# A change to a kernel

A Trainium2 kernel in raw Bass. Each change is traced through the code before it is run; then its result is given, and at the end why.

## The inputs

The reference program's inputs, by name, type and shape:

~~~text
L0_attn_x: float32 [1, 1024, 256]
L0_attn_W_c: float32 [256, 64]
L0_attn_W_cp: float32 [256, 192]
L0_attn_W_qc: float32 [192, 2048]
L0_attn_W_qr: float32 [192, 1024]
L0_attn_W_kc: float32 [64, 2048]
L0_attn_W_kr: float32 [256, 64]
L0_attn_W_v: float32 [64, 2048]
L0_attn_W_o: float32 [2048, 256]
L0_attn_W_idx: float32 [256, 1024]
L0_attn_W_gate: float32 [256, 8]
L0_attn_W_sq: float32 [128, 128]
L0_attn_W_sk: float32 [128, 128]
L0_attn_W_sv: float32 [128, 128]
L0_attn_W_iout: float32 [128, 256]
L0_ffn_gate_w: float32 [8, 256]
L0_ffn_expert_w: float32 [8, 256, 256]
L0_ffn_expert_b: float32 [8, 256]
~~~

## The kernel

This version passes the check below. Parts that the changes do not touch are left out, as marked.

~~~python
import numpy as np
import concourse.bass as bass
from concourse import mybir
from contextlib import ExitStack
F32 = mybir.dt.float32
BF16 = mybir.dt.bfloat16
U32 = mybir.dt.uint32
ALU = mybir.AluOpType
ACT = mybir.ActivationFunctionType
AX = mybir.AxisListType
P = 128
T, D = 1024, 256
NT, KD = T // P, D // P
E, O = 8, 256
CHUNKS = E // 2
NH, DK, DR, DV = 16, 128, 64, 128
KV, QL = 64, 192
QK = QL // 2
PAIRS = NH // 2
IH, ID, TOPK = 8, 128, 8
SEL = IH * TOPK
GT = 4
SCALE = 1.0 / float(np.sqrt(DK + DR))
EPS = 1e-5
MASKED = -1e30
BANK = 512
class Ring:
    def __init__(self, banks, full, free, order):
        self.banks, self.full, self.free = banks, full, free
        self.at = {key: i for i, key in enumerate(order)}
        self.n = len(order)
    def use(self, key):
        i = self.at[key]
        b = i % len(self.banks)
        return self.banks[b], self.full[b], self.free[b], i // len(self.banks)
UNITS = 2 * NT
LAG = 2
Q_LAG = 5
Q_LATE = (UNITS - Q_LAG) // 2 + 1
Q_SLOTS = 4
R_AT = {1: 6, 0: 14}
PV_AT = {1: 3, 0: 12}
Y_ORDER = [("y", 0, t, c) for t in range(NT) for c in range(CHUNKS)] \
    + [("absorb_k", i) for i in range(4)] + [("absorb_v", i) for i in range(4)] \
    + [("index_gate", i) for i in range(2)] + [("latent_kv", i) for i in range(2)] \
    + [("latent_q", i) for i in range(4)]
Y_TAIL = [("project", t) for t in range(NT)] \
    + [("y", 1, t, c) for t in range(NT) for c in range(CHUNKS)]
T_ORDER = [("xnT", 0, i) for i in range(4)] + [("wT", 0, i) for i in range(2)] \
    + [("xnT", 1, i) for i in range(4)] + [("keysT", i) for i in range(2)] \
    + [("queryT", j) for j in range(Q_LATE)]
M_ORDER = [("gate", 0)] + [("io_row",), ("io_all",)] + [("query", j) for j in range(NT)]
C_ORDER = [("bias", 0, i) for i in range(4)] \
    + [(s,) for s in ("onehot", "rows", "selected", "sqkv", "sscores", "smean", "sout", "io")]
def tiles_of(v):
    return v // 2 + 1
def chunks_of(v):
    return (tiles_of(v) + GT - 1) // GT
def loop_items():
    items = []
    for u in range(UNITS):
        v = (u - LAG) % UNITS
        items += [(u, "probsT", (v, c), u < LAG) for c in range(chunks_of(v))]
        if u % 2 == 1:
            j = (u - Q_LAG) // 2 % NT
            items.append((u, "queryT", (j,), False))
        for group, at in R_AT.items():
            if at == u:
                items.append((u, "sumsT", (group,), group == 1))
    return items
LOOP_ITEMS = loop_items()
assert len(LOOP_ITEMS) % 2 == 0
def turn_items(g, pair_count=PAIRS):
    first, last = isinstance(g, int) and g == 0, isinstance(g, int) and g == pair_count - 1
    base = len(T_ORDER)
    before = [len([i for i in range(base) if i % 2 == b]) for b in range(2)]
    missing = [len([1 for n, it in enumerate(LOOP_ITEMS) if it[3] and (base + n) % 2 == b]) for b in range(2)]
    count, out = [0, 0], {u: [] for u in range(UNITS)}
    for n, (u, kind, args, needs_earlier) in enumerate(LOOP_ITEMS):
        if first and needs_earlier:
            continue
        if last and kind == "queryT" and args[0] < Q_LATE:
            continue
        b = (base + n) % 2
        start = before[b] if first else before[b] - missing[b] + g * (len(LOOP_ITEMS) // 2)
        out[u].append((kind, args, b, start + count[b]))
        count[b] += 1
    return out
def turn_tail():
    last = turn_items(PAIRS - 1)
    seen = [0, 0]
    for items in last.values():
        for _, _, b, prior in items:
            seen[b] = prior + 1
    order = [("probsT", v, c) for v in (UNITS - 2, UNITS - 1) for c in range(chunks_of(v))] \
        + [("sumsT", 1)] + [("xnT", 2, i) for i in range(4)] + [("wT", 1, i) for i in range(2)]
    out = {}
    for i, key in enumerate(order):
        out[key] = (i % 2, seen[i % 2])
        seen[i % 2] += 1
    return out
def build(nc, a, out):
    ctx = ExitStack()
    with ctx:
        def sb(name, shape, dt=F32):
            return ctx.enter_context(nc.sbuf_tensor(name, shape, dt))
        def sem(name):
            return ctx.enter_context(nc.semaphore(name))
        x = sb("x", [P, NT, D])
        wexp = sb("wexp", [P, CHUNKS, KD, 2 * O])
        wgate = sb("wgate", [P, KD, E])
        bexp = sb("bexp", [E, O])
        wts = sb("wts", [P, NT, E])
        wT = sb("wT", [E, T])
        stats = sb("stats", [P, NT, 6])
        mv = sb("mv", [P, NT, 2])
        varE = sb("varE", [P, NT])
        sd = sb("sd", [P, NT])
        rs0 = sb("rs0", [P, NT])
        rstd = sb("rstd", [P, NT])
        logits = sb("logits", [P, NT, E])
        top = sb("top", [P, NT, 8])
        topi = sb("topi", [P, NT, 8], U32)
        topf = sb("topf", [P, NT, 2])
        gap = sb("gap", [P, NT])
        egap = sb("egap", [P, NT])
        w1 = sb("w1", [P, NT])
        w2 = sb("w2", [P, NT])
        hot = sb("hot", [P, 2, NT, E])
        iota8 = sb("iota8", [P, NT, E])
        wq = sb("wq", [QK, 2, NH, P])
        wcp = sb("wcp", [P, KD, QL])
        wkv = sb("wkv", [P, KD, P])
        widx_gate = sb("widx_gate", [P, KD, IH])
        cpT = sb("cpT", [QK, 2, T])
        kf = sb("kf", [P, NT, P])
        keysT = sb("keysT", [P, T])
        qtok = sb("qtok", [P, Q_SLOTS, 2, P])
        ropeA = sb("ropeA", [P, 4, DR])
        ropeB = sb("ropeB", [P, 4, DR])
        cosT = sb("cosT", [P, NT, DR])
        sinT = sb("sinT", [P, NT, DR])
        qT = sb("qT", [P, 2, T])
        probs = sb("probs", [P, 4, T])
        xn = probs[:, 0:2, :].rearrange("p a (t n) -> p (a t) n", n=D)
        xnT = probs[:, 2:4, :]
        pT0 = sb("pT0", [P, 2, GT, BANK])
        pT1 = sb("pT1", [P, 2, NT, BANK])
        ctxT = sb("ctxT", [P, PAIRS, T])
        absV = sb("absV", [P, PAIRS, O])
        negmax = sb("negmax", [P, 4])
        sums = sb("sums", [P, 2, GT, 2])
        rsum = sb("rsum", [P, 2, GT, 2])
        rwide = sb("rwide", [P, GT, 2, 64])
        rT = sb("rT", [P, 2, BANK])
        ident = sb("ident", [P, P])
        identb = sb("identb", [P, P], BF16)
        causal = sb("causal", [P, P], BF16)
        ones = sb("ones", [P, P])
        iorow = sb("iorow", [1, O])
        early1 = pT1[:, :, :, :].rearrange("p h k n -> p (h k n)")
        wo = early1[:, 0:4096].rearrange("p (h n) -> p h n", h=NH)
        wvT = early1[:, 4096:5120].rearrange("p (h n) -> p h n", h=NH)
        wkcT = early1[:, 5120:6144].rearrange("p (h n) -> p h n", h=NH)
        wosum = early1[:, 6144:8192].rearrange("p (h n) -> p h n", h=IH)
        early0 = pT0[:, :, :, :].rearrange("p h k n -> p (h k n)")
        wqcT = early0[:, 0:3072].rearrange("p (h n) -> p h n", h=NH)
        ws3 = early0[:, 3072:3584].rearrange("p (w n) -> p w n", w=4)
        early2 = ctxT[:, :, :].rearrange("p g n -> p (g n)")
        widx = early2[:, 0:2048].rearrange("p (k n) -> p k n", k=KD)
        iotaT = early2[0:SEL, 2048:3072]
        hotT = early2[0:SEL, 3072:4096]
        onehot = early2[:, 4096:4608].rearrange("p (t s) -> p t s", t=NT)
        gT = early2[0:IH, 4608:5632]
        rowsT = early2[:, 5632:5760].rearrange("p (k s) -> p k s", k=KD)
        selT = early2[:, 5760:5824]
        sqkT = early2[:, 5824:5952].rearrange("p (w s) -> p w s", w=2)
        sv = early2[0:SEL, 5952:6080]
        blockmask = early2[0:SEL, 6080:6144]
        groups = early2[0:SEL, 6144:6152]
        ssc = early2[0:SEL, 6152:6216]
        sp_ = early2[0:SEL, 6216:6280]
        smean = early2[0:SEL, 6280:6288]
        soutT = early2[:, 6288:6296]
        ioT = early2[:, 6296:6304]
        gtop = early2[0:IH, 6304:6312]
        gidx = early2[0:IH, 6312:6320].bitcast(U32)
        gidf = early2[0:IH, 6320:6328]
        idxp = early2[0:SEL, 6328:6329]
        snm = early2[0:SEL, 6329:6330]
        ssum = early2[0:SEL, 6330:6331]
        srs = early2[0:SEL, 6331:6332]
        sprob = early2[0:SEL, 6336:6400]
        S = [ctx.enter_context(nc.psum_tensor(f"S{i}", [P, 2 * BANK], F32)) for i in range(2)]
        TB = [ctx.enter_context(nc.psum_tensor(f"TB{i}", [P, BANK], F32)) for i in range(2)]
        M = ctx.enter_context(nc.psum_tensor("M", [P, BANK], F32))
        C = ctx.enter_context(nc.psum_tensor("C", [P, BANK], F32))
        YB = [S[i // 2][:, (i % 2) * BANK:(i % 2 + 1) * BANK] for i in range(4)]
        x_in = [sem(f"x_in{i}") for i in range(4)]
        wexp_in = [sem(f"wexp_in{i}") for i in range(CHUNKS)]
        gate_in, latent_in, absorb_in, rope_in = sem("gate_in"), sem("latent_in"), sem("absorb_in"), sem("rope_in")
        wo_in, index_in = sem("wo_in"), sem("index_in")
# ... lines 203 to 224 left out
        def y_use(key):
            if key in yr.at:
                return yr.use(key)
            i = Y_TAIL.index(key)
            return YB[i % 4], y_full[i % 4], y_free[i % 4], y_base + i // 4
        def t_use(key):
            if key in tr.at:
                return tr.use(key)
            b, prior = tail[key]
            return TB[b], t_full[b], t_free[b], prior
        def m_use(key):
            if key in mr.at:
                return mr.use(key)
            assert key == ("gate", 1)
            return M, m_full, m_free, mr.n + (PAIRS - 1) * NT
        def c_use(key):
            if key in cr.at:
                return cr.use(key)
            return C, c_full, c_free, cr.n + 2 * PAIRS + key[2]
        def m_query(g, j):
            return mr.n + g * NT + j
        def c_group(g, group):
            return cr.n + 2 * g + group
        def probsT_drain(drain, use, v, c):
            qt, h = v // 2, v % 2
            n = min(GT, tiles_of(v) - GT * c)
            pT = pT0 if qt < GT else pT1
            drain(use, pT[:, h, GT * c:GT * c + n, P * (qt % GT):P * (qt % GT + 1)],
                  lambda b: b[:, 0:n * P].rearrange("p (k n) -> p k n", k=n))
        block = ctx.enter_context(nc.Block())
# ... lines 255 to 286 left out
        def _(pool):
            steps = [0]
            def settle(ins):
                ins.then_inc(pool_step, 1)
                steps[0] += 1
                pool.wait_ge(pool_step, steps[0])
# ... lines 293 to 319 left out
            def rope(view, cos, sin, n, done):
                h = DR // 2
                pool.tensor_tensor(ropeA[:, 0:n, :], view, cos, ALU.mult).then_inc(pool_step, 1)
                pool.tensor_tensor(ropeB[:, 0:n, 0:h], view[:, :, h:DR], sin[:, :, 0:h], ALU.mult).then_inc(pool_step, 1)
                pool.tensor_tensor(ropeB[:, 0:n, h:DR], view[:, :, 0:h], sin[:, :, h:DR], ALU.mult).then_inc(pool_step, 1)
            def rope_add(view, n, done):
                pool.tensor_tensor(view, ropeA[:, 0:n, :], ropeB[:, 0:n, :], ALU.add).then_inc(done, 1)
# ... lines 327 to 339 left out
            def query_rope(n, j):
                view = qtok[:, j % Q_SLOTS, :, KV:P]
                tab = [t[:, j, :].unsqueeze(1).to_broadcast([P, 2, DR]) for t in (cosT, sinT)]
                pool.wait_ge(m_free, mr.at[("query", 0)] + 1 + n)
                if not isinstance(n, int) or n > 0:
                    pool.wait_ge(query_roped, n)
                rope(view, tab[0], tab[1], 2, query_roped)
                pool.wait_ge(pool_step, step_base + 3 + 3 * n)
                rope_add(view, 2, query_roped)
            def spread(n, group):
                pool.wait_ge(rsum_ready, n + 1)
                wide = rsum[:, group, :, :].unsqueeze(3).to_broadcast([P, GT, 2, 64])
                one = ones[:, 0:1].unsqueeze(2).unsqueeze(3).to_broadcast([P, GT, 2, 64])
                pool.tensor_tensor(rwide[:, :, :, :], wide, one, ALU.mult).then_inc(rwide_ready, 1)
            for j in range(NT):
                query_rope(j, j)
            def body(g):
                last = isinstance(g, int) and g == PAIRS - 1
                first = isinstance(g, int) and g == 0
                for u in range(UNITS):
                    if u == 1 and not first:
                        spread(2 * g - 1, 1)
                    if u == 9:
                        spread(2 * g, 0)
                    if u % 2 == 0 and not last:
                        query_rope(NT + g * NT + u // 2, u // 2)
            body(0)
            with pool.Fori(1, PAIRS - 1) as g:
                body(g)
            body(PAIRS - 1)
            spread(2 * PAIRS - 1, 1)
        @block.scalar
        def _(act):
            def root(n, half):
                act.wait_ge(var_ready, 2 * n + half + 1)
                act.activation(sd[:, 4 * half:4 * half + 4], varE[:, 4 * half:4 * half + 4], ACT.Sqrt) \
                    .then_inc(sd_ready, 1)
            def drain(use, dst, src_of, scale=None):
                bank, full, free, prior = use
                act.wait_ge(full, prior + 1)
                if scale is None:
                    act.copy(dst, src_of(bank)).then_inc(free, 1)
                else:
                    act.activation(dst, src_of(bank), ACT.Copy, scale=scale).then_inc(free, 1)
            def xnT_drain(n, i):
                drain(t_use(("xnT", n, i)), xnT[:, :, 256 * i:256 * i + 256],
                      lambda b: b[:, :].rearrange("p (k n) -> p k n", k=KD))
            def ffn(f):
                act.wait_ge(gap_ready, f + 1)
                act.activation(egap[:, :], gap[:, :], ACT.Exp).then_inc(egap_ready, 1)
                for i in range(2):
                    drain(t_use(("wT", f, i)), wT[:, BANK * i:BANK * (i + 1)], lambda b: b[0:E, :])
# ... lines 392 to 417 left out
            def query_copy(prior, j):
                act.wait_ge(m_full, prior + 1)
                act.copy(qtok[:, j % Q_SLOTS, :, :], M[:, 0:2 * P].rearrange("p (h n) -> p h n", h=2)).then_inc(m_free, 1)
            def queryT_drain(use, j):
                drain(use, qT[:, :, P * j:P * (j + 1)],
                      lambda b: b[:, 0:2 * P].rearrange("p (h n) -> p h n", h=2), scale=SCALE)
# ... lines 424 to 429 left out
            def body(g):
                last = isinstance(g, int) and g == PAIRS - 1
                items = turn_items(g)
                for u in range(UNITS):
                    qt, h = u // 2, u % 2
                    for kind, args, b, prior in items[u]:
                        if kind == "probsT" and args[1] == 1:
                            probsT_drain(drain, (TB[b], t_full[b], t_free[b], prior), *args)
                    act.wait_ge(negmax_ready, UNITS * g + u + 1)
                    act.activation(probs[:, u % 4, 0:P * (qt + 1)], S[u % 2][:, 0:P * (qt + 1)], ACT.Exp,
                                   bias=negmax[:, u % 4:u % 4 + 1],
                                   accum_out=sums[:, qt // GT, qt % GT, h:h + 1]).then_inc(probs_ready, 1)
                    if h == 0 and not last:
                        query_copy(m_query(g, qt), qt)
                    for kind, args, b, prior in items[u]:
                        use = (TB[b], t_full[b], t_free[b], prior)
                        if kind == "queryT":
                            queryT_drain(use, args[0])
                        elif kind == "sumsT":
                            drain(use, rT[:, args[0], :], lambda bank: bank[:, :])
            body(0)
            with act.Fori(1, PAIRS - 1) as g:
                body(g)
            body(PAIRS - 1)
            for v in (UNITS - 2, UNITS - 1):
                probsT_drain(drain, t_use(("probsT", v, 1)), v, 1)
            drain(t_use(("sumsT", 1)), rT[:, 1, :], lambda bank: bank[:, :])
# ... lines 457 to 462 left out
        def _(pe):
            def begin(use):
                bank, full, free, prior = use
                if not isinstance(prior, int) or prior > 0:
                    pe.wait_ge(free, prior)
                return bank
            def xnT_turn(n):
                for i in range(4):
                    use = t_use(("xnT", n, i))
                    bank = begin(use)
                    pe.wait_ge(xn_ready, NT * n + 2 * i + 2)
                    for t in range(2):
                        for k in range(KD):
                            mm = pe.transpose(bank[:, k * 256 + t * P:k * 256 + (t + 1) * P],
                                              xn[:, 2 * i + t, k * P:(k + 1) * P], ident[:, :])
                    mm.then_inc(use[1], 1)
            def xnT_wait(n, i):
                use = t_use(("xnT", n, i))
                pe.wait_ge(use[2], use[3] + 1)
            def bias(f, i):
                use = c_use(("bias", f, i))
                bank = begin(use)
                w = t_use(("wT", f, i // 2))
                pe.wait_ge(w[2], w[3] + 1)
                for t in range(2):
                    mm = pe.matmul(bank[:, t * O:(t + 1) * O], wT[:, (2 * i + t) * P:(2 * i + t + 1) * P],
                                   bexp[:, :], start=True, stop=True)
                mm.then_inc(use[1], 1)
# ... lines 491 to 557 left out
            for i in range(2):
                use = yr.use(("latent_kv", i))
                bank = begin(use)
                for t in range(4):
                    for k in range(KD):
                        mm = pe.matmul(bank[:, t * P:(t + 1) * P], xnT[:, k, (4 * i + t) * P:(4 * i + t + 1) * P],
                                       wkv[:, k, :], start=(k == 0), stop=(k == KD - 1))
                mm.then_inc(use[1], 1)
            for i in range(4):
                use = yr.use(("latent_q", i))
                bank = begin(use)
                m, n = i // 2, i % 2
                for k in range(KD):
                    mm = pe.matmul(bank[0:QK, :], wcp[:, k, m * QK:(m + 1) * QK], xnT[:, k, BANK * n:BANK * (n + 1)],
                                   start=(k == 0), stop=(k == KD - 1))
                mm.then_inc(use[1], 1)
            for i in range(2):
                use = tr.use(("keysT", i))
                bank = begin(use)
                pe.wait_ge(key_roped, i + 1)
                for t in range(4):
                    mm = pe.transpose(bank[:, t * P:(t + 1) * P], kf[:, 4 * i + t, :], ident[:, :])
                mm.then_inc(use[1], 1)
            def index_step(name):
                use = cr.use((name,)) if (name,) in cr.at else mr.use((name,))
                return use, begin(use)
            def sel_onehot():
                use, bank = index_step("onehot")
                pe.wait_ge(hot_ready, 1)
                for t in range(NT):
                    mm = pe.transpose(bank[:, t * SEL:(t + 1) * SEL], hotT[:, t * P:(t + 1) * P], ident[0:SEL, 0:SEL])
                mm.then_inc(use[1], 1)
            def sel_rows():
                use, bank = index_step("rows")
                for k in range(KD):
                    for t in range(NT):
                        mm = pe.matmul(bank[:, k * SEL:(k + 1) * SEL], xn[:, t, k * P:(k + 1) * P], onehot[:, t, :],
                                       start=(t == 0), stop=(t == NT - 1))
                mm.then_inc(use[1], 1)
            def sel_states():
                use, bank = index_step("selected")
                for h in range(IH):
                    for k in range(KD):
                        mm = pe.matmul(bank[:, h * TOPK:(h + 1) * TOPK], widx[:, k, h * ID:(h + 1) * ID],
                                       rowsT[:, k, h * TOPK:(h + 1) * TOPK], start=(k == 0), stop=(k == KD - 1))
                mm.then_inc(use[1], 1)
            def sel_qkv():
                use, bank = index_step("sqkv")
                for w in range(2):
                    pe.matmul(bank[:, w * SEL:(w + 1) * SEL], ws3[:, w, :], selT, start=True, stop=True)
                pe.matmul(bank[0:SEL, P:2 * P], selT, ws3[:, 2, :], start=True, stop=True).then_inc(use[1], 1)
            def sel_scores():
                use, bank = index_step("sscores")
                pe.matmul(bank[0:SEL, 0:SEL], sqkT[:, 0, :], sqkT[:, 1, :], start=True, stop=True).then_inc(use[1], 1)
            def sel_mean():
                use, bank = index_step("smean")
                pe.wait_ge(sprob_ready, 1)
                pe.wait_ge(masks_made, 5)
                pe.matmul(bank[0:SEL, 0:IH], sprob, groups, start=True, stop=True).then_inc(use[1], 1)
            def sel_out():
                use, bank = index_step("sout")
                pe.matmul(bank[:, 0:IH], sv, smean, start=True, stop=True).then_inc(use[1], 1)
            def sel_io():
                use, bank = index_step("io")
                pe.matmul(bank[:, 0:IH], ws3[:, 3, :], soutT, start=True, stop=True).then_inc(use[1], 1)
            def sel_row():
                use, bank = index_step("io_row")
                last_c = cr.use(("io",))
                pe.wait_ge(last_c[2], last_c[3] + 1)
                pe.wait_ge(wosum_ready, 1)
                for h in range(IH):
                    mm = pe.matmul(bank[0:1, 0:O], ioT[:, h:h + 1], wosum[:, h, :], start=(h == 0), stop=(h == IH - 1))
                mm.then_inc(use[1], 1)
            def sel_all():
                use, bank = index_step("io_all")
                pe.matmul(bank[:, 0:O], ones[0:1, :], iorow[:, :], start=True, stop=True).then_inc(use[1], 1)
            for step in (sel_onehot, sel_rows, sel_states, sel_qkv, sel_scores, sel_mean, sel_out, sel_io,
                         sel_row, sel_all):
                step()
            def query(prior, pair, j):
                pe.wait_ge(m_free, prior)
                cols = wq[:, :, :, :].rearrange("p k h n -> p k (h n)")
                for k in range(2):
                    mm = pe.matmul(M[:, 0:2 * P], cpT[:, k, j * P:(j + 1) * P],
                                   cols[:, k, bass.ds(pair * 2 * P, 2 * P)], start=(k == 0), stop=(k == 1))
                mm.then_inc(m_full, 1)
            def query_turn(use, n, j):
                bank = begin(use)
                pe.wait_ge(query_roped, n + 1)
                for h in range(2):
                    mm = pe.transpose(bank[:, h * P:(h + 1) * P], qtok[:, j % Q_SLOTS, h, :], ident[:, :])
                mm.then_inc(use[1], 1)
            for key in [("latent_q", i) for i in range(4)]:
                use = yr.use(key)
                pe.wait_ge(use[2], use[3] + 1)
            for j in range(NT):
                query(mr.use(("query", j))[3], 0, j)
                if j >= 2:
                    query_turn(tr.use(("queryT", j - 2)), j - 2, j - 2)
            def scores(g, u):
                qt, h = u // 2, u % 2
                w = P * (qt + 1)
                s = S[u % 2]
                for c in range(0, w, BANK):
                    n = min(BANK, w - c)
                    mm = pe.matmul(s[:, c:c + n], qT[:, h, P * qt:P * (qt + 1)], keysT[:, c:c + n],
                                   start=True, stop=(c + n < w))
                pe.matmul(s[:, P * qt:w], identb[:, :], causal[:, :], start=False, stop=True) \
                    .then_inc(scores_ready, 1)
            def probs_turn(use, v, c):
                bank = begin(use)
                n = min(GT, tiles_of(v) - GT * c)
                for k in range(n):
                    kt = GT * c + k
                    mm = pe.transpose(bank[:, k * P:(k + 1) * P], probs[:, v % 4, kt * P:(kt + 1) * P], ident[:, :])
                mm.then_inc(use[1], 1)
            def sums_turn(use, n):
                bank = begin(use)
                pe.wait_ge(rwide_ready, n + 1)
                for t in range(GT):
                    mm = pe.transpose(bank[:, t * P:(t + 1) * P], rwide[:, t, :, :].rearrange("p h n -> p (h n)"), ident[:, :])
                mm.then_inc(use[1], 1)
            def pv(group, kt, prior):
                if kt == 0:
                    pe.wait_ge(c_free, prior)
                pT, kts = (pT0, GT) if group == 0 else (pT1, NT)
                q0 = max(0, kt - GT * group) * P
                for h in range(2):
                    mm = pe.matmul(C[64 * h:64 * h + 64, q0:BANK], kf[:, kt, 0:KV], pT[:, h, kt, q0:BANK],
                                   start=(kt == 0), stop=(kt == kts - 1))
                if kt == kts - 1:
                    mm.then_inc(c_full, 1)
            for i in range(4):
                pe.wait_ge(y_free[i], y_base)
            pe.wait_ge(tr.use(("keysT", 0))[2], tr.use(("keysT", 0))[3] + 1)
            pe.wait_ge(tr.use(("keysT", 1))[2], tr.use(("keysT", 1))[3] + 1)
            pe.wait_ge(masks_made, 5)
            def turn(g, kind, args, b, prior):
                use = (TB[b], t_full[b], t_free[b], prior)
                if kind == "probsT":
                    probs_turn(use, *args)
                elif kind == "queryT":
                    j = args[0]
                    query_turn(use, NT * g + j if j >= Q_LATE else NT * (g + 1) + j, j)
                else:
                    sums_turn(use, 2 * g - 1 if args[0] == 1 else 2 * g)
            def body(g):
                first, last = isinstance(g, int) and g == 0, isinstance(g, int) and g == PAIRS - 1
                items = turn_items(g)
                for u in range(UNITS):
                    if not first or u >= 2:
                        pe.wait_ge(probs_ready, UNITS * g + u - 1)
                    probs_items = [it for it in items[u] if it[0] == "probsT"]
                    for item in probs_items[:1]:
                        turn(g, *item)
                    scores(g, u)
                    for item in probs_items[1:]:
                        turn(g, *item)
                    if not first and PV_AT[1] <= u < PV_AT[1] + NT:
                        pv(1, u - PV_AT[1], c_group(g - 1, 1))
                    if PV_AT[0] <= u < PV_AT[0] + GT:
                        pv(0, u - PV_AT[0], c_group(g, 0))
                    if u % 2 == 0 and not last:
                        query(m_query(g, u // 2), g + 1, u // 2)
                    for item in items[u]:
                        if item[0] != "probsT":
                            turn(g, *item)
            body(0)
            with pe.Fori(1, PAIRS - 1) as g:
                body(g)
            body(PAIRS - 1)
            def project(t):
                use = y_use(("project", t))
                bank = begin(use)
                for g in range(PAIRS):
                    mm = pe.matmul(bank[:, 0:O], ctxT[:, g, t * P:(t + 1) * P], absV[:, g, :],
                                   start=(g == 0), stop=(g == PAIRS - 1))
                mm.then_inc(use[1], 1)
            pe.wait_ge(probs_ready, UNITS * PAIRS)
            for v in (UNITS - 2, UNITS - 1):
                for c in range(chunks_of(v)):
                    probs_turn(t_use(("probsT", v, c)), v, c)
            pe.wait_ge(c_free, c_group(PAIRS - 1, 0) + 1)
            for t in range(GT):
                project(t)
            sums_turn(t_use(("sumsT", 1)), 2 * PAIRS - 1)
            for c in range(2):
                use = t_use(("probsT", UNITS - 1, c))
                pe.wait_ge(use[2], use[3] + 1)
            for kt in range(NT):
                pv(1, kt, c_group(PAIRS - 1, 1))
            pe.wait_ge(c_free, c_group(PAIRS - 1, 1) + 1)
            for t in range(GT, NT):
                project(t)
            xnT_turn(2)
            ffn(1, 2)
        @block.vector
        def _(dve):
            steps = [0]
            def settle(ins):
                ins.then_inc(dve_step, 1)
                steps[0] += 1
                dve.wait_ge(dve_step, steps[0])
            def tick(ins):
                ins.then_inc(dve_step, 1)
                steps[0] += 1
            def norm(n, half):
                ts = range(4 * half, 4 * half + 4)
                hs = slice(4 * half, 4 * half + 4)
                for t in ts:
                    if n == 0 and t % 2 == 0:
                        dve.wait_ge(x_in[t // 2], 16)
                    tick(dve.bn_stats(stats[:, t, :], x[:, t, :]))
                dve.wait_ge(dve_step, steps[0])
                for t in ts:
                    tick(dve.bn_aggr(mv[:, t, :], stats[:, t, :]))
                dve.wait_ge(dve_step, steps[0])
                dve.tensor_scalar(varE[:, hs], mv[:, hs, 1], EPS, None, ALU.add).then_inc(var_ready, 1)
                dve.wait_ge(sd_ready, 2 * n + half + 1)
                settle(dve.reciprocal(rs0[:, hs], sd[:, hs]))
                settle(dve.scalar_tensor_tensor(out=rs0[:, hs], in0=varE[:, hs], scalar=0.5, in1=rs0[:, hs],
                                                op0=ALU.mult, op1=ALU.mult))
                settle(dve.scalar_tensor_tensor(out=rs0[:, hs], in0=sd[:, hs], scalar=0.5, in1=rs0[:, hs],
                                                op0=ALU.mult, op1=ALU.add))
                settle(dve.reciprocal(rstd[:, hs], rs0[:, hs]))
                for t in ts:
                    dve.tensor_scalar(xn[:, t, :], x[:, t, :], mv[:, t, 0:1], rstd[:, t:t + 1],
                                      ALU.subtract, ALU.mult).then_inc(xn_ready, 1)
            def route(f):
                bank, full, free, prior = m_use(("gate", f))
                dve.wait_ge(full, prior + 1)
                dve.tensor_copy(logits[:, :, :], bank[:, 0:NT * E].rearrange("p (t e) -> p t e", t=NT)).then_inc(free, 1)
                dve.wait_ge(free, prior + 1)
                for t in range(NT):
                    tick(dve.max(top[:, t, :], logits[:, t, :]))
                dve.wait_ge(dve_step, steps[0])
                dve.tensor_tensor(gap[:, :], top[:, :, 1], top[:, :, 0], ALU.subtract).then_inc(gap_ready, 1)
                for t in range(NT):
                    tick(dve.max_index(topi[:, t, :], top[:, t, :], logits[:, t, :]))
                dve.wait_ge(dve_step, steps[0])
                settle(dve.tensor_copy(topf[:, :, :], topi[:, :, 0:2]))
                if f == 0:
                    dve.wait_ge(iotas_made, 1)
                for k in range(2):
                    tick(dve.tensor_tensor(hot[:, k, :, :], iota8[:, :, :],
                                           topf[:, :, k:k + 1].to_broadcast([P, NT, E]), ALU.is_equal))
                dve.wait_ge(egap_ready, f + 1)
                settle(dve.tensor_scalar(w2[:, :], egap[:, :], 2.0, 2.0, ALU.mult, ALU.add))
                settle(dve.reciprocal(w1[:, :], w2[:, :]))
                settle(dve.tensor_tensor(w2[:, :], w1[:, :], egap[:, :], ALU.mult))
                for k, w in enumerate((w1, w2)):
                    tick(dve.tensor_tensor(hot[:, k, :, :], hot[:, k, :, :],
                                           w[:, :].unsqueeze(2).to_broadcast([P, NT, E]), ALU.mult))
                dve.wait_ge(dve_step, steps[0])
                dve.tensor_tensor(wts[:, :, :], hot[:, 0, :, :], hot[:, 1, :, :], ALU.add).then_inc(wts_ready, 1)
                dve.wait_ge(wts_ready, f + 1)
            def combine(f, t):
                for c in range(CHUNKS):
                    bank, full, free, prior = y_use(("y", f, t, c))
                    dve.wait_ge(full, prior + 1)
                    for e in range(2):
                        ins = dve.scalar_tensor_tensor(out=x[:, t, :], in0=bank[:, e * O:(e + 1) * O],
                                                       scalar=wts[:, t, 2 * c + e:2 * c + e + 1], in1=x[:, t, :],
                                                       op0=ALU.mult, op1=ALU.add)
                        if e == 0:
                            settle(ins)
                        else:
                            ins.then_inc(free, 1)
                            dve.wait_ge(free, prior + 1)
            def add_bias(f, i):
                bank, full, free, prior = c_use(("bias", f, i))
                dve.wait_ge(full, prior + 1)
                ins = dve.tensor_tensor(x[:, 2 * i:2 * i + 2, :], bank[:, :].rearrange("p (t n) -> p t n", t=2),
                                        x[:, 2 * i:2 * i + 2, :], ALU.add)
                ins.then_inc(free, 1)
                dve.wait_ge(free, prior + 1)
            norm(0, 0)
            norm(0, 1)
            route(0)
            for t in range(NT):
                combine(0, t)
                if t in (2, 4, 6):
                    add_bias(0, t // 2 - 1)
                if t == 4:
                    norm(1, 0)
            add_bias(0, 3)
            norm(1, 1)
            def take(name, dst, src):
                bank, full, free, prior = cr.use((name,)) if (name,) in cr.at else mr.use((name,))
                dve.wait_ge(full, prior + 1)
                dve.tensor_copy(dst, src(bank)).then_inc(free, 1)
            for i in range(2):
                use = yr.use(("index_gate", i))
                dve.wait_ge(use[2], use[3] + 1)
            settle(dve.max(gtop, gT))
            settle(dve.max_index(gidx, gtop, gT))
            dve.tensor_copy(gidf, gidx).then_inc(index_listed, 1)
            dve.wait_ge(index_spread, 16)
            dve.wait_ge(iotas_made, 2)
            dve.tensor_scalar(hotT, iotaT, idxp, None, ALU.is_equal).then_inc(hot_ready, 1)
            take("onehot", onehot, lambda b: b[:, :].rearrange("p (t s) -> p t s", t=NT))
            take("rows", rowsT, lambda b: b[:, 0:KD * SEL].rearrange("p (k s) -> p k s", k=KD))
            take("selected", selT, lambda b: b[:, 0:SEL])
            bank, full, free, prior = cr.use(("sqkv",))
            dve.wait_ge(full, prior + 1)
            tick(dve.tensor_copy(sv, bank[0:SEL, P:2 * P]))
            dve.tensor_copy(sqkT, bank[:, 0:2 * SEL].rearrange("p (w s) -> p w s", w=2)).then_inc(free, 1)
            bank, full, free, prior = cr.use(("sscores",))
            dve.wait_ge(full, prior + 1)
            dve.wait_ge(masks_made, 5)
            dve.scalar_tensor_tensor(out=ssc, in0=bank[0:SEL, 0:SEL], scalar=1.0 / float(np.sqrt(ID)), in1=blockmask,
                                     op0=ALU.mult, op1=ALU.add).then_inc(free, 1)
            dve.wait_ge(free, prior + 1)
            dve.tensor_reduce(snm, ssc, AX.X, ALU.max, negate=True).then_inc(sscore_ready, 1)
            dve.wait_ge(sexp_ready, 1)
            settle(dve.reciprocal(srs, ssum))
            dve.tensor_scalar(sprob, sp_, srs, None, ALU.mult).then_inc(sprob_ready, 1)
            take("smean", smean, lambda b: b[0:SEL, 0:IH])
            take("sout", soutT, lambda b: b[:, 0:IH])
            take("io", ioT, lambda b: b[:, 0:IH])
            take("io_row", iorow[:, :], lambda b: b[0:1, 0:O])
            bank, full, free, prior = mr.use(("io_all",))
            dve.wait_ge(full, prior + 1)
            dve.tensor_tensor(x[:, :, :], x[:, :, :], bank[:, 0:O].unsqueeze(1).to_broadcast([P, NT, O]), ALU.add) \
                .then_inc(free, 1)
            def drain(use, dst, src_of):
                bank, full, free, prior = use
                dve.wait_ge(full, prior + 1)
                dve.tensor_copy(dst, src_of(bank)).then_inc(free, 1)
            def group_sums(group, n):
                dve.wait_ge(probs_ready, n)
                dve.reciprocal(rsum[:, group, :, :], sums[:, group, :, :]).then_inc(rsum_ready, 1)
            def context(g, group, prior, r_use):
                dve.wait_ge(c_full, prior + 1)
                dve.wait_ge(r_use[2], r_use[3] + 1)
                flat = ctxT[:, :, :].rearrange("p g n -> p (g n)")
                dve.tensor_tensor(flat[:, bass.ds(g * T + group * BANK, BANK)], C[:, :], rT[:, group, :], ALU.mult) \
                    .then_inc(c_free, 1)
            def sums_use(items, group):
                (kind, args, b, prior), = [i for i in items[R_AT[group]] if i[0] == "sumsT"]
                return TB[b], t_full[b], t_free[b], prior
            def body(g):
                first = isinstance(g, int) and g == 0
                items = turn_items(g)
                for u in range(UNITS):
                    qt = u // 2
                    for kind, args, b, prior in items[u]:
                        if kind == "probsT" and args[1] == 0:
                            probsT_drain(drain, (TB[b], t_full[b], t_free[b], prior), *args)
                    dve.wait_ge(scores_ready, UNITS * g + u + 1)
                    dve.tensor_reduce(negmax[:, u % 4:u % 4 + 1], S[u % 2][:, 0:P * (qt + 1)], AX.X, ALU.max,
                                      negate=True).then_inc(negmax_ready, 1)
                    if u == 0 and not first:
                        b0 = sums_before(g)
                        context(g - 1, 0, c_group(g - 1, 0), b0)
                    if u == 1 and not first:
                        group_sums(1, UNITS * g)
                    if u == 9:
                        group_sums(0, UNITS * g + 8)
                    if u == PV_AT[1] + NT and not first:
                        context(g - 1, 1, c_group(g - 1, 1), sums_use(items, 1))
            def sums_before(g):
                if isinstance(g, int):
                    return sums_use(turn_items(g - 1), 0)
                return sums_use(turn_items(g - 1), 0)
            body(0)
            with dve.Fori(1, PAIRS - 1) as g:
                body(g)
            body(PAIRS - 1)
            group_sums(1, UNITS * PAIRS)
            context(PAIRS - 1, 0, c_group(PAIRS - 1, 0), sums_before(PAIRS))
            for v in (UNITS - 2, UNITS - 1):
                probsT_drain(drain, t_use(("probsT", v, 0)), v, 0)
            def residual(t):
                bank, full, free, prior = y_use(("project", t))
                dve.wait_ge(full, prior + 1)
                ins = dve.tensor_tensor(x[:, t, :], bank[:, 0:O], x[:, t, :], ALU.add)
                ins.then_inc(free, 1)
                dve.wait_ge(free, prior + 1)
            for t in range(GT):
                residual(t)
            norm(2, 0)
            last_r = t_use(("sumsT", 1))
            context(PAIRS - 1, 1, c_group(PAIRS - 1, 1), last_r)
            for t in range(GT, NT):
                residual(t)
            norm(2, 1)
            route(1)
            for t in range(NT):
                combine(1, t)
                if t in (2, 4, 6):
                    add_bias(1, t // 2 - 1)
            add_bias(1, 3)
def kernel(L0_attn_x, L0_attn_W_c, L0_attn_W_cp, L0_attn_W_qc, L0_attn_W_qr, L0_attn_W_kc, L0_attn_W_kr, L0_attn_W_v,
           L0_attn_W_o, L0_attn_W_idx, L0_attn_W_gate, L0_attn_W_sq, L0_attn_W_sk, L0_attn_W_sv, L0_attn_W_iout,
           L0_ffn_gate_w, L0_ffn_expert_w, L0_ffn_expert_b):
    import concourse.bacc as bacc
    from concourse.bass_utils import run_bass_kernel_spmd
    halves = np.concatenate([np.arange(0, DR, 2), np.arange(1, DR, 2)])
    inv = 1.0 / 10000.0 ** (np.arange(0, DR, 2)[:DR // 2].astype(np.float32) / DR)
    freqs = np.outer(np.arange(T, dtype=np.float32), inv)
    cos, sin = np.cos(freqs).astype(np.float32), np.sin(freqs).astype(np.float32)
    def np_(v):
        return np.asarray(v)
    def tiles(v, p):
        v = np_(v)
        return v.reshape(v.shape[0] // p, p, -1).transpose(1, 0, 2)
    data = {
        "x": np_(L0_attn_x).reshape(T, D),
        "gate_w": tiles(np_(L0_ffn_gate_w).T, P),
        "expert_b": np_(L0_ffn_expert_b),
        "expert_w": np_(L0_ffn_expert_w).reshape(CHUNKS, 2, O, KD, P).transpose(4, 0, 3, 1, 2).reshape(P, CHUNKS, KD, 2 * O),
        "W_qc": np_(L0_attn_W_qc).reshape(QL, NH, DK).transpose(2, 1, 0),
        "W_kc": np_(L0_attn_W_kc).reshape(KV, NH, DK).transpose(2, 1, 0),
        "W_v": np_(L0_attn_W_v).reshape(KV, NH, DV).transpose(2, 1, 0),
        "W_o": np_(L0_attn_W_o).reshape(NH, DV, D).transpose(1, 0, 2),
        "W_qr": np_(L0_attn_W_qr).reshape(2, QK, NH, DR)[..., halves].transpose(1, 0, 2, 3),
        "W_cp": tiles(L0_attn_W_cp, P),
        "W_c": tiles(L0_attn_W_c, P),
        "W_kr": tiles(np_(L0_attn_W_kr)[:, halves], P),
        "cos": tiles(np.concatenate([cos, cos], axis=1), P),
        "sin": tiles(np.concatenate([-sin, sin], axis=1), P),
        "W_idx": tiles(L0_attn_W_idx, P),
        "W_gate": tiles(L0_attn_W_gate, P),
        "W_sq": np_(L0_attn_W_sq),
        "W_sk": np_(L0_attn_W_sk),
        "W_sv": np_(L0_attn_W_sv),
        "W_iout": np_(L0_attn_W_iout)[:, 0:DV],
    }
    nc = bacc.Bacc("TRN2", target_bir_lowering=False, num_devices=1)
    arrays, a = {}, {}
    for name, v in data.items():
        v = np.ascontiguousarray(v)
        arrays[f"in_{name}"] = v
        a[name] = nc.dram_tensor(f"in_{name}", v.shape, mybir.dt.from_np(v.dtype), kind="ExternalInput").ap()
    out = nc.dram_tensor("out", (T, D), F32, kind="ExternalOutput").ap()
    build(nc, a, out)
    r = run_bass_kernel_spmd(nc, [arrays], core_ids=[0])
    return r.results[0]["out"].reshape(1, T, D)
~~~

## The check

Each version is built for the chip and then run in the instruction-level simulator with its race detector on. The run must end, and the outputs must be finite and agree with the reference within bounds. A version can fail by a data race, a semaphore race, a deadlock, NaN or inf, wrong values, a read of memory that it has not written, or a refusal by the build. The simulator fills memory that was never written with NaN and refuses most reads of bytes that still belong to an earlier tile.

## Change 1, to the kernel above

~~~diff
--- before.py
+++ after.py
@@ -39,7 +39,8 @@
 Q_LATE = (UNITS - Q_LAG) // 2 + 1
 Q_SLOTS = 4
 R_AT = {1: 6, 0: 14}
-PV_AT = {1: 3, 0: 12}
+PV_AT = {1: 4, 0: UNITS - 2}
+PV0_LATE = GT - (UNITS - PV_AT[0])
 Y_ORDER = [("y", 0, t, c) for t in range(NT) for c in range(CHUNKS)] \
     + [("absorb_k", i) for i in range(4)] + [("absorb_v", i) for i in range(4)] \
     + [("index_gate", i) for i in range(2)] + [("latent_kv", i) for i in range(2)] \
@@ -715,8 +716,10 @@
                         turn(g, *item)
                     if not first and PV_AT[1] <= u < PV_AT[1] + NT:
                         pv(1, u - PV_AT[1], c_group(g - 1, 1))
-                    if PV_AT[0] <= u < PV_AT[0] + GT:
+                    if u >= PV_AT[0]:
                         pv(0, u - PV_AT[0], c_group(g, 0))
+                    if not first and u < PV0_LATE:
+                        pv(0, u + GT - PV0_LATE, c_group(g - 1, 0))
                     if u % 2 == 0 and not last:
                         query(m_query(g, u // 2), g + 1, u // 2)
                     for item in items[u]:
@@ -737,6 +740,8 @@
             for v in (UNITS - 2, UNITS - 1):
                 for c in range(chunks_of(v)):
                     probs_turn(t_use(("probsT", v, c)), v, c)
+            for kt in range(GT - PV0_LATE, GT):
+                pv(0, kt, c_group(PAIRS - 1, 0))
             pe.wait_ge(c_free, c_group(PAIRS - 1, 0) + 1)
             for t in range(GT):
                 project(t)
@@ -907,7 +912,7 @@
                     dve.wait_ge(scores_ready, UNITS * g + u + 1)
                     dve.tensor_reduce(negmax[:, u % 4:u % 4 + 1], S[u % 2][:, 0:P * (qt + 1)], AX.X, ALU.max,
                                       negate=True).then_inc(negmax_ready, 1)
-                    if u == 0 and not first:
+                    if u == PV0_LATE and not first:
                         b0 = sums_before(g)
                         context(g - 1, 0, c_group(g - 1, 0), b0)
                     if u == 1 and not first:
~~~

### Trace

1. The diff in order.
   - Constants: `PV_AT` goes from {1: 3, 0: 12} to {1: 4, 0: 14}. `PV0_LATE` = 4 - (16 - 14) = 2.
   - PE body: group 0 runs kt 0, 1 at u = 14, 15, and kt 2, 3 at u = 0, 1 of the next turn. This touches bank `C`, `pT0`, `c_full` and `c_free`. Group 1 now runs at u = 4..11.
   - PE tail: kt 2, 3 of the last pair are issued after the four tail `probs_turn` calls.
   - Vector body: `context(g - 1, 0, ...)` moves from u = 0 to u = 2. Through `PV_AT[1] + NT`, `context(g - 1, 1, ...)` moves from u = 11 to u = 12.

2. Indices and accumulation in `C`. For pair 0, u = 14 and 15 give kt 0 and 1; in turn 1, `u + GT - PV0_LATE` gives 2 and 3. `start=(kt == 0)` and `stop=(kt == kts - 1)` still each fire once per half. No other matmul targets `C` between u = 15 and the next u = 1, so the open sum is not cleared. For a middle g the order is the same. The counts hold too: one `c_full` increment per group, at kt 3 or kt 7.

3. Does PE reuse `C` too soon? `pv(1, 0)` at u = 4 waits `c_free` for cr.n + 2(g-1) + 1, which the vector context at u = 2 supplies. `pv(0, 0)` at u = 14 waits for cr.n + 2g, supplied by the context at u = 12. The u = 2 context needs `c_full` from PE's u = 1, and the u = 12 context needs it from u = 11. Neither wait points forward, so the body makes progress and reads and writes of the bank are ordered.

4. Can `pT0` be overwritten before the late reads? Its first new write in turn g is v = 0 at u = 2, and that drain waits on a transpose issued after `pv(0, 3)` at u = 1. The Trainium skill's TensorE page says matmuls start and complete in program order, so that `t_full` covers the earlier reads. Closed.

5. `pT1` is now read one unit later: kt 6 at u = 10 and kt 7 at u = 11. The new drains at those units, v = 8 and 9, write kt 0..4 only. Their transposes follow `pv(1, 4)` at u = 8. v = 12, the first to write kt 6, comes at u = 14. No overlap.

6. Does moving the context lose a wait? At u = 1 `group_sums(1, ...)` lets Pool's `spread` overwrite `rwide`, and formerly the context at u = 0 had waited for the group 0 `sumsT` drain. Still, vector waits `scores_ready` at u = 15, whose PE instruction follows the u = 14 `sums_turn`. In-order PE completion covers that read of `rwide`. `rT[:, 0, :]` is not rewritten until u = 14, so the later context reads the right values.

7. Tail, PE side. The order list gives (14,0) bank 0, (14,1) bank 1, (15,0) bank 0, (15,1) bank 1. With s = `seen[0]`, (14,0) has prior s and (15,0) has prior s + 1. `begin` for (15,0) runs `pe.wait_ge(free, prior)`, so it needs `t_free[0]` at s + 1: the drain of (14,0). Only after all four turns comes `for kt in range(GT - PV0_LATE, GT): pv(0, kt, ...)`.

8. Tail, vector side. Who drains (14,0)? ACT's tail takes only chunk 1. Vector takes chunk 0, but in this order: `group_sums(1, UNITS * PAIRS)`, then `context(PAIRS - 1, 0, ...)`, then `probsT_drain(drain, t_use(("probsT", v, 0)), v, 0)`. That context starts with `dve.wait_ge(c_full, prior + 1)`, where prior = cr.n + 14. After `pv(1, 7)` for pair 6, `c_full` is cr.n + 14. The fifteenth increment is `pv(0, 3)` of pair 7, which formerly ran at u = 15 and now sits behind (15,0).

9. The cycle is complete: PE at (15,0) waits for vector's drain of (14,0), vector waits in `context` for `c_full`, and that increment lies later in PE's stream. ACT can drain (14,1), which frees bank 1 only. Pool's last `spread` increments neither semaphore. No schedule escapes, since both queues are issued in order.

10. Weighing: the body's moved reads and writes stay ordered and its values stay right. The tail stall is certain and independent of timing, met after the last pair's loop. Lines left out, including part of `ffn`, cannot add the missing increment to the streams in between, which are printed. The forecast is a hang with PE and vector waiting on each other.

Verdict before the run: it deadlocks (chance of passing: 3 in 100).

### Result

The version deadlocked.

~~~text
DeadlockException: Deadlock detected!
simulate(): machine quiescent with 49 timeline(s) still parked — deadlock:
  core 0 I-2044: parked on SemWait { wait: SyncWait { sync_type: semaphore, id: 135, ant_name: Some("t_free0"), wait_mode: sem_ge_imm, wait_value: Some(140), wait_reg: None }, receive_overhead_ns: 29 }
  core 0 I-2988: parked on SemWait { wait: SyncWait { sync_type: semaphore, id: 139, ant_name: Some("c_full"), wait_mode: sem_ge_imm, wait_value: Some(27), wait_reg: None }, receive_overhead_ns: 11 }
  core 0 I-3293: parked on SemWait { wait: SyncWait { sync_type: semaphore, id: 96, ant_name: Some("barrier_Pool_Activation_PE_DVE_SP_gather"), wait_mode: sem_ge_imm, wait_value: Some(4), wait_reg: None }, receive_overhead_ns: 8 }
~~~

## Trying a fix

Step 9 of the trace found this cycle. `t_free0` at 140 is PE's wait for (15,0), with s = 139; `c_full` at 27 is vector's `context`, since cr.n is 12. `pv(0, 3)` supplies 27, so the patch issues the late pair ahead of the tail transposes.

~~~diff
--- before.py
+++ after.py
@@ -738,9 +738,9 @@
                 mm.then_inc(use[1], 1)
             pe.wait_ge(probs_ready, UNITS * PAIRS)
+            for kt in range(GT - PV0_LATE, GT):
+                pv(0, kt, c_group(PAIRS - 1, 0))
             for v in (UNITS - 2, UNITS - 1):
                 for c in range(chunks_of(v)):
                     probs_turn(t_use(("probsT", v, c)), v, c)
-            for kt in range(GT - PV0_LATE, GT):
-                pv(0, kt, c_group(PAIRS - 1, 0))
             pe.wait_ge(c_free, c_group(PAIRS - 1, 0) + 1)
             for t in range(GT):
~~~

`pv(0, 2)` and `pv(0, 3)` now need no tail drain, so `c_full` reaches 27 and vector goes on to drain (14,0). Their `pT0` inputs were drained by u = 9 of the last turn, and later bank waits cover those drains. The counts do not change. Steps 3 to 6 order the accesses of the moved body work, so a pass is likely. Chance of passing: 93 in 100.

The patched version passed the check.

The pass confirms that issuing the last pair's late matmuls ahead of the tail transposes breaks the cycle, and that the patched version has no further fault the simulator finds; it was not run on a chip. The patch cures the fault and leaves the body's moved work as the change set it. It gives up only the last pair's placement of kt 2 and 3 behind the four tail `probs_turn` calls.

## Why change 1 failed

The rule comes from the code: each engine issues its stream in order, so a stream stops at a wait whose only increment lies behind another stopped stream's wait. Before the change, `pv(0, 3)` of the last pair ran at u = 15, ahead of every tail transpose, so vector's `context` needed nothing from PE's tail. A chip (not run) would hang on the failing version too, since no schedule in the printed streams supplies either increment.

The trace in hindsight. The forecast was right. Steps 7 to 9 decided it: the TB0 reuse, the vector tail order and the closed cycle. The trace left s symbolic; recounted, bank 0 starts the last turn at 9 - 3 + 7 × 17 = 125 and takes 14 items, so s = 139. The pass of the patched version also supports steps 2 to 6, under the simulator only, that the moved body accesses stay ordered.

To carry over. When matmuls that complete an accumulation are moved behind transposes sharing a ring of PSUM banks, check that no bank wait of those transposes needs a drain that its engine issues only after its own wait for the accumulation.
